# A change to a kernel

A Trainium2 kernel in Tile. Each change is traced through the code before it is run; then its result is given, and at the end why.

## The inputs

The reference program's inputs, by name, type and shape:

~~~text
r_user_embedding: float32 [1024, 128]
r_item_historical_embedding: float32 [1024, 100, 128]
r_item_embedding: float32 [1024, 128]
r_mask: int32 [1024, 100]
r_sequential_length: int32 [1024]
L0_rec_gru_Wih: float32 [384, 128]
L0_rec_gru_Whh: float32 [384, 128]
L0_rec_gru_bih: float32 [384]
L0_rec_gru_bhh: float32 [384]
L0_rec_att_W0: float32 [80, 512]
L0_rec_att_b0: float32 [80]
L0_rec_att_W1: float32 [40, 80]
L0_rec_att_b1: float32 [40]
L0_rec_att_W2: float32 [1, 40]
L0_rec_att_b2: float32 [1]
L0_rec_aug_Wr: float32 [128, 256]
L0_rec_aug_br: float32 [128]
L0_rec_aug_Wu: float32 [128, 256]
L0_rec_aug_bu: float32 [128]
L0_rec_aug_Wh: float32 [128, 256]
L0_rec_aug_bh: float32 [128]
L0_rec_ph_W0: float32 [200, 640]
L0_rec_ph_b0: float32 [200]
L0_rec_ph_W1: float32 [80, 200]
L0_rec_ph_b1: float32 [80]
L0_rec_ph_W2: float32 [1, 80]
L0_rec_ph_b2: float32 [1]
~~~

## The kernel

This version passes the check below.

~~~python
from contextlib import ExitStack
import concourse.bass as bass
import concourse.tile as tile
from concourse import mybir
from concourse.bass import ts
from concourse.masks import make_identity
from concourse._compat import with_exitstack
F32 = mybir.dt.float32
BF16 = mybir.dt.bfloat16
I32 = mybir.dt.int32
U8 = mybir.dt.uint8
AF = mybir.ActivationFunctionType
ALU = mybir.AluOpType
AX = mybir.AxisListType
PSUM = bass.MemoryType.PSUM
DRAM = bass.MemoryType.DRAM
P = 128
B = 1024
T = 100
HB = 512
NH = B // HB
NG = B // P
GH = HB // P
R = 32
KH = HB // R
NK = B // R
A0, A1 = 80, 40
M0, M1 = 200, 80
MC = 100
RB = (0, 64)
RX = (slice(0, 41), slice(64, 105))
F1 = (slice(0, 40), slice(64, 104))
SC = (40, 104)
F0 = (((slice(41, 121), slice(0, 80)),), ((slice(0, 64), slice(0, 64)), (slice(105, 121), slice(64, 80))))
RK = 121
ENDS = ((*range(8, 89, 8), 92, 96, 98, T), (*range(4, 93, 8), 96, 98, T))
G = 4
READ = [G] + [2 * G] * ((T - G) // (2 * G))
FIRST = [sum(READ[:q]) for q in range(len(READ))]
AHEAD = 2
GATHER = 70
EIGHTH, FALL = 8, 41
SPARE = (10, 40)
ROOM = [[EIGHTH * (HB + n) - FALL * t for t in range(T)] for n in SPARE]
WIDTHS = [[min(HB, 2 * -(-r // (2 * EIGHTH))) for r in room] for room in ROOM] + [[HB] * T]
@with_exitstack
def kernel_body(ctx: ExitStack, tc: tile.TileContext, a: dict, out: bass.AP):
    nc = tc.nc
    const = ctx.enter_context(tc.tile_pool(name="const", bufs=1))
    dram = ctx.enter_context(tc.tile_pool(name="dram", bufs=1, space=DRAM))
    keys_d = [dram.tile([NK * P, n * R], F32, name=f"keys_d{q}") for q, n in enumerate(READ)]
    mask_d = dram.tile([T, B], BF16, name="mask_d")
    inv_d = dram.tile([B, 2], I32, name="inv_d")
    over_d = dram.tile([1, 1], I32, name="over_d")
    att_d = [dram.tile([T, HB], F32, name=f"att_d{i}") for i in range(NH)]
    pooled_d = dram.tile([B, P], F32, name="pooled_d")
    rlen_d = dram.tile([NG, P], F32, name="rlen_d")
    part_d = dram.tile([B, M0], F32, name="part_d")
    def load(name, shape, src=None, dt=F32):
        t = const.tile(shape, dt, name=name)
        nc.sync.dma_start(out=t, in_=a[name] if src is None else src)
        return t
    ident = const.tile([P, P], F32, name="ident")
    item = const.tile([P, B], F32, name="item")
    hist = const.tile([P, B], F32, name="hist")
    pooled = const.tile([P, NK, R], F32, name="pooled")
    idx = const.tile([P, GH, NH * 2], I32, name="idx")
    idx_k = const.tile([P, KH, NH], I32, name="idx_k")
    h3 = [const.tile([P, HB], F32, name=f"h3_{i}") for i in range(NH)]
    mid = ctx.enter_context(tc.tile_pool(name="mid", bufs=2))
    later = {}
    def gather(dst, src, g, i):
        nc.gpsimd.indirect_dma_start(
            out=dst,
            out_offset=None,
            in_=src,
            in_offset=bass.IndirectOffsetOnAxis(ap=idx[:, g, 2 * i : 2 * i + 1], axis=0),
        )
    rows = {}
    def load_rows(q, i, width, tiles):
        n = READ[q]
        r = rows[q, i] = tiles.tile(
            [P, KH, n * R], F32, tag="once" if q == 0 else "rows", name="rows"
        )
        for k in range(-(-width // R)):
            nc.gpsimd.indirect_dma_start(
                out=r[:, k, :],
                out_offset=None,
                in_=keys_d[q],
                in_offset=bass.IndirectOffsetOnAxis(ap=idx_k[:, k, i : i + 1], axis=0),
            )
            yield
    def all_of(steps):
        for _ in steps:
            pass
    def gru_phase(pools):
        wih = const.tile([P, 3, P], F32, name="wih")
        nc.sync.dma_start(out=wih, in_=a["wih"])
        xp = pools.enter_context(tc.tile_pool(name="xp", bufs=8))
        x_first = xp.tile([P, HB], F32, name="x")
        nc.sync.dma_start(out=x_first, in_=a["hist_x"][0][:, :HB])
        bih = load("bih", [P, 3])
        bhh = load("bhh", [P, 3])
        x_second = xp.tile([P, HB], F32, name="x")
        nc.sync.dma_start(out=x_second, in_=a["hist_x"][0][:, HB:])
        whh = load("whh", [P, 3, P])
        pre = pools.enter_context(tc.tile_pool(name="pre", bufs=1))
        nc.sync.dma_start(out=item, in_=a["item"])
        w0 = load("w0", [P, 4, A0])
        make_identity(nc, ident)
        brz = const.tile([P, 2], F32, name="brz")
        nc.vector.tensor_add(brz, bih[:, 0:2], bhh[:, 0:2])
        wk, wkq, wq, w12, bm = [], [], [], [], []
        bx = const.tile([P, 1], F32, name="bx")
        for i in range(NH):
            for l, n in ((wk, "wk"), (wkq, "wkq"), (wq, "wq")):
                l.append(const.tile([P, P], F32, name=f"{n}{i}"))
                nc.gpsimd.memset(l[i], 0.0)
            w12.append(const.tile([P, A1 + 1], F32, name=f"w12_{i}"))
            nc.gpsimd.memset(w12[i], 0.0)
            bm.append(const.tile([P, 1], F32, name=f"bm{i}"))
            nc.gpsimd.memset(bm[i], 0.0)
            for f, s in F0[i]:
                nc.vector.tensor_add(wk[i][:, f], w0[:, 0, s], w0[:, 2, s])
                nc.vector.tensor_copy(wkq[i][:, f], w0[:, 3, s])
                nc.vector.tensor_sub(wq[i][:, f], w0[:, 1, s], w0[:, 2, s])
                nc.sync.dma_start(out=w12[i][f, :A1], in_=a["w1"][s, :])
                nc.sync.dma_start(out=bm[i][f, :], in_=a["b0"][s, :])
            nc.sync.dma_start(out=w12[i][F1[i], A1:], in_=a["w2"])
            nc.sync.dma_start(out=bx[F1[i], :], in_=a["b1"])
            nc.sync.dma_start(
                out=bx[SC[i] : SC[i] + 1, :], in_=a["b2"].partition_broadcast(1)
            )
        nc.gpsimd.memset(hist, 0.0)
        s_bs = []
        for j in range(2 * NH):
            s_bs.append(const.tile([P, HB], F32, name=f"s_b{j}"))
            nc.gpsimd.memset(s_bs[j], 0.0)
        q0 = pre.tile([P, B], F32, name="q0")
        hp = pools.enter_context(tc.tile_pool(name="hp", bufs=6))
        wp = pools.enter_context(tc.tile_pool(name="wp", bufs=2))
        sp = pools.enter_context(tc.tile_pool(name="sp", bufs=2))
        kp = pools.enter_context(tc.tile_pool(name="kp", bufs=8))
        ps = pools.enter_context(tc.tile_pool(name="ps", bufs=6, space=PSUM))
        pa = pools.enter_context(tc.tile_pool(name="pa", bufs=2, space=PSUM))
        for i in range(NH):
            pq = pa.tile([P, HB], F32, tag="a", name="pq")
            nc.tensor.matmul(
                pq, lhsT=wq[i], rhs=item[:, ts(i, HB)], start=True, stop=True
            )
            nc.scalar.activation(q0[:, ts(i, HB)], pq, AF.Identity, bias=bm[i])
        def load_later():
            mask_ti = mid.tile([T, B], I32, name="mask_ti", tag="once")
            nc.sync.dma_start(out=mask_ti, in_=a["mask_ti"])
            mask_tb = mid.tile([T, B], BF16, name="mask_tb", tag="once")
            nc.vector.tensor_copy(mask_tb, mask_ti)
            nc.sync.dma_start(out=mask_d, in_=mask_tb)
            yield
            on = pre.tile([P, NK, T], U8, name="on")
            later["on"] = on
            for i in reversed(range(NH)):
                mask_i = mid.tile([P, KH, T], I32, name="mask_i", tag="once")
                for p in range(0, P, R):
                    nc.sync.dma_start(
                        out=mask_i[p : p + R],
                        in_=a["mask"][ts(i, HB), :].rearrange("(k r) t -> r k t", r=R),
                    )
                nc.vector.tensor_scalar(
                    on[:, ts(i, KH), :], mask_i, 1.0, None, ALU.is_equal
                )
                yield
            len_i = pre.tile([P, NG], I32, name="len_i")
            nc.sync.dma_start(out=len_i, in_=a["len_i"].rearrange("(g p) -> p g", p=P))
            length = pre.tile([P, NG], F32, name="length")
            nc.vector.tensor_copy(length, len_i)
            step_i = pre.tile([P, T], I32, name="step_i")
            nc.gpsimd.iota(step_i, pattern=[[1, T]], base=0, channel_multiplier=0)
            step = pre.tile([P, T], F32, name="step")
            nc.vector.tensor_copy(step, step_i)
            alive = mid.tile([P, NG, T], F32, name="alive", tag="once")
            nc.vector.tensor_tensor(
                out=alive,
                in0=length.unsqueeze(2).to_broadcast([P, NG, T]),
                in1=step.unsqueeze(1).to_broadcast([P, NG, T]),
                op=ALU.is_gt,
            )
            rlen = pre.tile([P, NG], F32, name="rlen")
            nc.vector.reciprocal(rlen, length)
            nc.sync.dma_start(out=rlen_d.rearrange("g p -> p g"), in_=rlen)
            yield
            ones = pre.tile([P, 1], F32, name="ones")
            nc.vector.memset(ones, 1.0)
            count = pa.tile([1, T], F32, tag="a", name="count")
            for g in range(NG):
                nc.tensor.matmul(
                    count, lhsT=ones, rhs=alive[:, g, :], start=g == 0, stop=g == NG - 1
                )
            over = pre.tile([1, len(SPARE)], F32, name="over")
            for j, n in enumerate(SPARE):
                room_i = pre.tile([1, T], I32, name="room_i")
                nc.gpsimd.iota(
                    room_i,
                    pattern=[[-NH * FALL, T]],
                    base=NH * EIGHTH * (HB + n),
                    channel_multiplier=0,
                )
                room = pre.tile([1, T], F32, name="room")
                nc.vector.tensor_copy(room, room_i)
                nc.vector.scalar_tensor_tensor(
                    out=room,
                    in0=count,
                    scalar=float(EIGHTH),
                    in1=room,
                    op0=ALU.mult,
                    op1=ALU.is_gt,
                )
                nc.vector.tensor_reduce(over[:, j : j + 1], room, AX.X, ALU.max)
            nc.vector.tensor_add(over[:, 0:1], over[:, 0:1], over[:, 1:2])
            over_i = pre.tile([1, 1], I32, name="over_i")
            nc.vector.tensor_copy(over_i, over[:, 0:1])
            nc.sync.dma_start(out=over_d, in_=over_i)
            yield
            len_r = mid.tile([P, B], I32, name="len_r", tag="once")
            nc.sync.dma_start(out=len_r, in_=a["len_i"].partition_broadcast(P))
            order = mid.tile([P, B], F32, name="order", tag="once")
            nc.vector.tensor_copy(order, len_r)
            yield
            row = mid.tile([P, B], F32, name="row", tag="once")
            nc.gpsimd.iota(
                row,
                pattern=[[1, B]],
                base=0,
                channel_multiplier=0,
                allow_small_or_imprecise_dtypes=True,
            )
            nc.vector.scalar_tensor_tensor(
                out=order, in0=order, scalar=float(B), in1=row, op0=ALU.mult, op1=ALU.subtract
            )
            ids = pre.tile([P, NG, 2], I32, name="ids")
            nc.gpsimd.iota(ids[:, :, 0], pattern=[[P, NG]], base=0, channel_multiplier=1)
            own = pre.tile([P, NG], F32, name="own")
            nc.vector.tensor_copy(own, ids[:, :, 0])
            r3 = pre.tile([P, 1], F32, name="r3")
            quarter = pre.tile([P, 1], F32, name="quarter")
            nc.vector.memset(quarter, 0.0)
            for p in range(R, P, R):
                nc.vector.tensor_scalar(
                    r3, own[:, 0:1], float(p), float(R), ALU.is_ge, ALU.mult
                )
                nc.vector.tensor_add(quarter, quarter, r3)
            nc.vector.tensor_sub(r3, own[:, 0:1], quarter)
            nc.vector.tensor_scalar_mul(r3, r3, -3.0)
            place = pre.tile([P, NG], F32, name="place")
            nc.vector.tensor_scalar(
                place, own, float(P // R), r3, ALU.mult, ALU.add
            )
            nc.vector.tensor_copy(ids[:, :, 1], place)
            yield
            nc.vector.scalar_tensor_tensor(
                out=own, in0=length, scalar=float(B), in1=own, op0=ALU.mult, op1=ALU.subtract
            )
            yield
            rank = pre.tile([P, NG], F32, name="rank")
            rank_i = pre.tile([P, NG], I32, name="rank_i")
            for g in range(NG):
                above = mid.tile([P, B], F32, name="above", tag="once")
                nc.vector.tensor_scalar(
                    above, order, own[:, g : g + 1], None, ALU.is_gt
                )
                nc.vector.tensor_reduce(rank[:, g : g + 1], above, AX.X, ALU.add)
                yield
            nc.vector.tensor_copy(rank_i, rank)
            for g in range(NG):
                nc.gpsimd.indirect_dma_start(
                    out=inv_d,
                    out_offset=bass.IndirectOffsetOnAxis(ap=rank_i[:, g : g + 1], axis=0),
                    in_=ids[:, g, :],
                    in_offset=None,
                )
                yield
            nc.sync.dma_start(
                out=idx, in_=inv_d.rearrange("(g p i) o -> p g (i o)", p=P, i=NH)
            )
            place_i = pre.tile([P, KH, NH, 2], I32, name="place_i")
            for p in range(0, P, R):
                nc.sync.dma_start(
                    out=place_i[p : p + R],
                    in_=inv_d.rearrange("(k r i) o -> r k (i o)", r=R, i=NH),
                )
            nc.vector.tensor_scalar(idx_k, place_i[:, :, :, 1], quarter, None, ALU.add)
            yield
            len_k = pre.tile([P, NK], I32, name="len_k")
            for p in range(0, P, R):
                nc.sync.dma_start(
                    out=len_k[p : p + R], in_=a["len_i"].rearrange("(k r) -> r k", r=R)
                )
            last = pre.tile([P, NK], F32, name="last")
            nc.vector.tensor_copy(last, len_k)
            column = pre.tile([P, R], F32, name="column")
            nc.vector.tensor_scalar(column, step[:, :R], quarter, None, ALU.add)
            used = pre.tile([P, NK, R], U8, name="used")
            nc.vector.tensor_tensor(
                out=used,
                in0=last.unsqueeze(2).to_broadcast([P, NK, R]),
                in1=column.unsqueeze(1).to_broadcast([P, NK, R]),
                op=ALU.is_gt,
            )
            later["used"] = used
            yield
            for n, shape in (
                ("wr", [P, 2, P]),
                ("wu", [P, 2, P]),
                ("wh", [P, 2, P]),
                ("br", [P, 1]),
                ("bu", [P, 1]),
                ("bh", [P, 1]),
                ("m0", [P, 5, M0]),
                ("c0", [MC, M0 // MC]),
                ("m1", [MC, M0 // MC, M1]),
                ("c1", [M1, 1]),
                ("m2", [M1, 1]),
            ):
                later[n] = load(n, shape)
                yield
            later["c2"] = load("c2", [P, 1], a["c2"].rearrange("a b -> (a b)").partition_broadcast(P))
        class Half:
            def __init__(self, i):
                self.i = i
                self.cols = ts(i, HB)
                self.ks = ts(i, KH)
                self.h = {}
                self.mv = self.old = None
                self.block = 0
                self.top = self.den = None
                self.stages = []
                self.todo = []
                self.x = {0: x_second if i else x_first}
                self.m = {}
                self.kt = {}
                self.s_bs = s_bs[i::NH]
            def load(self, t, again=False):
                if t or again:
                    x = xp.tile([P, HB], F32, name="x")
                    nc.sync.dma_start(out=x, in_=a["hist_x"][t][:, self.cols])
                    self.x[t] = x
            def load_mask(self, t):
                m = xp.tile([P, HB], BF16, name="m")
                nc.sync.dma_start(
                    out=m, in_=mask_d[t, self.cols].partition_broadcast(P)
                )
                self.m[t] = m
            def history(self, t):
                acc = hist[:, self.cols]
                x, m = self.x.pop(t), self.m.pop(t)
                d = wp.tile([P, HB], F32, tag="kw", name="xm")
                nc.gpsimd.tensor_mul(d, x, m)
                nc.gpsimd.tensor_add(acc, acc, d)
            def gru(self, t):
                x = self.x[t]
                h = self.h[t - 1] if t else hist[:, self.cols]
                hn = hp.tile([P, HB], F32, tag="h", name="hn")
                self.h[t] = hn
                def gate(g, parts):
                    p = ps.tile([P, HB], F32, tag="g", name=f"ps{g}")
                    for j, (w, v) in enumerate(parts):
                        nc.tensor.matmul(
                            p,
                            lhsT=w[:, g, :],
                            rhs=v,
                            start=(j == 0),
                            stop=(j == len(parts) - 1),
                        )
                    return p
                both = ((wih, x), (whh, h)) if t else ((wih, x),)
                pr = gate(0, both)
                r = wp.tile([P, HB], F32, tag="r", name="r")
                nc.scalar.activation(r, pr, AF.Sigmoid, bias=brz[:, 0:1])
                if t:
                    ph = gate(2, ((whh, h),))
                pi = gate(2, ((wih, x),))
                pz = gate(1, both)
                nc.scalar.activation(pz, pz, AF.Sigmoid, bias=brz[:, 1:2])
                u = wp.tile([P, HB], F32, tag="u", name="u")
                if t:
                    nc.vector.scalar_tensor_tensor(
                        out=u,
                        in0=ph,
                        scalar=bhh[:, 2:3],
                        in1=r,
                        op0=ALU.add,
                        op1=ALU.mult,
                    )
                else:
                    nc.vector.tensor_scalar_mul(u, r, bhh[:, 2:3])
                nc.vector.tensor_add(pi, pi, u)
                nc.scalar.activation(pi, pi, AF.Tanh, bias=bih[:, 2:3])
                d = wp.tile([P, HB], F32, tag="d", name="d")
                nc.vector.tensor_sub(d, h, pi)
                nc.vector.tensor_mul(d, pz, d)
                nc.vector.tensor_add(hn, pi, d)
            def transpose(self, t):
                q, n = divmod(t, G)
                h = self.h.pop(t) if t < T - 1 else self.h[t]
                if n == 0:
                    self.kt[q] = kp.tile([P, KH, G, R], F32, name="kt")
                kt = self.kt[q]
                nc.vector.transpose(kt[:, :, n, :], h.rearrange("p (k r) -> p k r", r=R))
                if n == G - 1:
                    row, part = divmod(q + 1, 2) if q else (0, 0)
                    nc.sync.dma_start(
                        out=keys_d[row].rearrange("(k p) m -> p k m", p=P)[
                            :, self.ks, ts(part, G * R)
                        ],
                        in_=kt.rearrange("p k n c -> p k (n c)"),
                    )
            def attend(self, t):
                i = self.i
                mv = wp.tile([P, HB], F32, name="mv", bufs=4)
                self.old, self.mv = self.mv, mv
                if t == T:
                    nc.gpsimd.memset(mv, 0.0)
                if t >= T:
                    return
                h = self.h[t]
                kq = wp.tile([P, HB], F32, name="kq")
                nc.vector.tensor_mul(kq, h, item[:, self.cols])
                p = pa.tile([P, HB], F32, tag="a", name="pm")
                nc.tensor.matmul(p, lhsT=wk[i], rhs=h, start=True, stop=False)
                nc.tensor.matmul(p, lhsT=wkq[i], rhs=kq, start=False, stop=True)
                f = wp.tile([P, HB], F32, name="f")
                nc.vector.tensor_add(f, p, q0[:, self.cols])
                nc.scalar.activation(mv, f, AF.Relu)
            def score(self, t):
                s = t - 2
                if s < 0:
                    return
                ends = ENDS[self.i]
                b0 = ends[self.block - 1] if self.block else 0
                s_b = self.s_bs[self.block % 2]
                nc.sync.dma_start(
                    out=s_b.rearrange("(p r) f -> p r f", r=R)[:, s - b0, :],
                    in_=self.mv[SC[self.i] : SC[self.i] + 1, :]
                    .unsqueeze(1)
                    .to_broadcast([1, P // R, HB]),
                )
                if s == ends[self.block] - 1:
                    self.softmax()
            def softmax(self):
                ends, j = ENDS[self.i], self.block
                b0, b1 = (ends[j - 1] if j else 0), ends[j]
                n, last = b1 - b0, b1 == T
                rows = n + (1 if j else 0)
                on = later["on"][:, self.ks, b0:b1]
                s_b, top_old, den_old = self.s_bs[j % 2], self.top, self.den
                e = sp.tile([P, KH, 2 * G + 1], F32, name="e", bufs=6)
                top = sp.tile([P, KH], F32, name="top", bufs=5)
                den = sp.tile([P, KH], F32, name="den", bufs=5)
                self.top, self.den = top, den
                self.block += 1
                def scores():
                    pt = pa.tile([P, KH, R], F32, tag="a", name="pt")
                    nc.vector.transpose(pt, s_b.rearrange("p (k r) -> p k r", r=R))
                    nc.vector.tensor_mul(e[:, :, :n], pt[:, :, :n], on)
                    nc.vector.tensor_reduce(top, e[:, :, :n], AX.X, ALU.max)
                    if j:
                        nc.vector.tensor_max(top, top, top_old)
                        nc.vector.tensor_sub(e[:, :, n], top_old, top)
                    nc.vector.tensor_sub(
                        e[:, :, :n],
                        e[:, :, :n],
                        top.unsqueeze(2).to_broadcast([P, KH, n]),
                    )
                    nc.scalar.activation(e[:, :, :rows], e[:, :, :rows], AF.Exp)
                def sums():
                    nc.vector.tensor_mul(e[:, :, :n], e[:, :, :n], on)
                    nc.vector.tensor_reduce(den, e[:, :, :n], AX.X, ALU.add)
                    if j:
                        old = sp.tile([P, KH], F32, name="old")
                        nc.vector.tensor_mul(old, den_old, e[:, :, n])
                        nc.vector.tensor_add(den, den, old)
                    if last:
                        nc.vector.reciprocal(den, den)
                    if j:
                        self.todo.append((e, n, None))
                    self.todo += [(e, t - b0, t) for t in range(b0, b1)]
                self.stages += [scores, sums]
            def stage(self):
                if self.stages:
                    self.stages.pop(0)()
            def pool(self, count, eng):
                while count and self.todo:
                    e, n, t = self.todo.pop(0)
                    if t is None:
                        eng.tensor_mul(
                            pooled[:, self.ks, :],
                            pooled[:, self.ks, :],
                            e[:, :, n].unsqueeze(2).to_broadcast([P, KH, R]),
                        )
                        continue
                    count -= 1
                    acc = pooled[:, self.ks, :]
                    k = self.kt[t // G][:, :, t % G, :]
                    w = e[:, :, n].unsqueeze(2).to_broadcast([P, KH, R])
                    if t == 0:
                        eng.tensor_mul(acc, k, w)
                    else:
                        d = wp.tile([P, KH, R], F32, name="kw")
                        eng.tensor_mul(d, k, w)
                        eng.tensor_add(acc, acc, d)
                    if t % G == G - 1:
                        del self.kt[t // G]
            def weights(self):
                used = later["used"][:, self.ks, :]
                att = hp.tile([P, KH, R], F32, tag="h", name="att")
                nc.vector.tensor_mul(
                    att, used, self.den.unsqueeze(2).to_broadcast([P, KH, R])
                )
                nc.vector.tensor_mul(att, att, pooled[:, self.ks, :])
                to = pooled_d[self.cols, :].rearrange("(k r) (p c) -> p r k c", r=R, c=R)
                for p in range(P // R):
                    (nc.scalar if p % 2 else nc.sync).dma_start(
                        out=to[p], in_=att[p * R : (p + 1) * R]
                    )
            def features(self):
                cols = self.cols
                rlen = xp.tile([P, HB], F32, tag="x", name="rlen")
                nc.sync.dma_start(
                    out=rlen,
                    in_=rlen_d.rearrange("g p -> (g p)")[cols].partition_broadcast(P),
                )
                nc.gpsimd.tensor_mul(hist[:, cols], hist[:, cols], rlen)
                cross = xp.tile([P, HB], F32, tag="x", name="cross")
                nc.gpsimd.tensor_mul(cross, item[:, cols], hist[:, cols])
                user = xp.tile([P, HB], F32, tag="x", name="user")
                nc.sync.dma_start(out=user, in_=a["user"][:, cols])
                part = kp.tile([P, GH, M0], F32, tag="kt", name="part")
                for g in range(GH):
                    b = slice(self.i * HB + g * P, self.i * HB + (g + 1) * P)
                    comb = (user[:, ts(g, P)], item[:, b], hist[:, b], cross[:, ts(g, P)])
                    p = ps.tile([P, M0], F32, tag="g", name="pf")
                    for c, v in enumerate(comb):
                        nc.tensor.matmul(
                            p,
                            lhsT=v,
                            rhs=later["m0"][:, c, :],
                            start=(c == 0),
                            stop=(c == len(comb) - 1),
                        )
                    nc.scalar.copy(part[:, g, :], p)
                nc.sync.dma_start(
                    out=part_d[cols, :].rearrange("(g p) f -> p g f", p=P), in_=part
                )
        def sort_weights(i):
            r = xp.tile([P, GH, P], F32, tag="x", name="att_r")
            p = ps.tile([P, HB], F32, tag="g", name="pw")
            for g in range(GH):
                gather(r[:, g, :], pooled_d, g, i)
                nc.tensor.transpose(p[:, ts(g, P)], r[:, g, :], ident)
            att = hp.tile([P, HB], F32, tag="h", name="att_t")
            nc.vector.tensor_copy(att, p)
            nc.sync.dma_start(out=att_d[i], in_=att[:T, :])
            first = ps.tile([P, HB], F32, tag="g", name="first")
            nc.tensor.matmul(
                first,
                lhsT=ident[:, 0:1].to_broadcast([P, P]),
                rhs=att,
                start=True,
                stop=True,
            )
            nc.scalar.copy(h3[i], first)
        halves = [Half(i) for i in range(NH)]
        def attend_more(t):
            if t:
                p = pa.tile([P, HB], F32, tag="a", name="px")
                for half in halves:
                    i = half.i
                    nc.tensor.matmul(
                        p[RX[i], :],
                        lhsT=w12[i][:RK, :],
                        rhs=half.old[:RK, :],
                        start=True,
                        stop=True,
                    )
                for half in halves:
                    r = RX[half.i]
                    nc.scalar.activation(half.mv[r, :], p[r, :], AF.Relu, bias=bx[r, :])
            for half in halves:
                half.score(t)
        rest = None
        early = [load_rows(0, i, HB, mid) for i in range(NH)]
        late = 6
        for s in range(T):
            if s == 2:
                rest = load_later()
            if rest is not None:
                next(rest, None)
            for half in halves:
                for n in range(AHEAD, 0, -1) if s == 0 else (AHEAD,):
                    if s + n < T:
                        half.load(s + n)
                        if s + n >= late:
                            half.load_mask(s + n)
                half.gru(s)
                if s:
                    half.attend(s - 1)
                    half.transpose(s - 1)
                if s and half.i:
                    attend_more(s - 1)
                half.stage()
                n, odd = divmod(s - 2 * late, 2)
                if 0 <= n < late and not odd:
                    half.load(n, again=True)
                    half.load_mask(n)
                if s >= late:
                    half.history(s)
                else:
                    half.x.pop(s)
                if 0 <= n < late and odd:
                    half.history(n)
                half.pool(2, nc.gpsimd)
                if s >= GATHER:
                    next(early[half.i], None)
        for half in halves:
            half.attend(T - 1)
            half.transpose(T - 1)
        attend_more(T - 1)
        for half in halves:
            while half.stages:
                half.stage()
        halves[0].pool(T, nc.gpsimd)
        halves[1].pool(T, nc.vector)
        for t in (T, T + 1):
            for half in halves:
                half.attend(t)
            attend_more(t)
        for half in halves:
            while half.stages:
                half.stage()
            half.pool(T, nc.vector)
            half.weights()
        for half in halves:
            half.features()
        for i in range(NH):
            sort_weights(i)
    def augru_phase(pools, widths):
        wp = pools.enter_context(tc.tile_pool(name="wp3", bufs=3))
        sp = pools.enter_context(tc.tile_pool(name="sp3", bufs=2))
        kp = pools.enter_context(tc.tile_pool(name="kp3", bufs=4))
        ps = pools.enter_context(tc.tile_pool(name="ps3", bufs=8, space=PSUM))
        wr, wu, wh = later["wr"], later["wu"], later["wh"]
        keys, att = {}, {(0, i): h3[i] for i in range(NH)}
        def load_att(t, i):
            w = widths[t]
            at = wp.tile([P, HB], F32, name="at", bufs=6)
            nc.sync.dma_start(
                out=at[:, :w], in_=att_d[i][t, :w].partition_broadcast(P)
            )
            att[t, i] = at
        def load_key(t, i):
            q = max(j for j, first in enumerate(FIRST) if first <= t)
            w = -(-widths[t] // R)
            k = wp.tile([P, KH, R], F32, name="k3", bufs=6)
            nc.vector.transpose(
                k[:, :w, :], rows[q, i][:, :w, ts(t - FIRST[q], R)]
            )
            k = k.rearrange("p k r -> p (k r)")
            keys[t, i] = k
        def step(t, i):
            w = widths[t]
            k, at, h = keys.pop((t, i))[:, :w], att.pop((t, i))[:, :w], h3[i][:, :w]
            def gate(m, v, name):
                p = ps.tile([P, HB], F32, tag="g", name=name)[:, :w]
                nc.tensor.matmul(p, lhsT=m[:, 1, :], rhs=k, start=True, stop=v is None)
                if v is not None:
                    nc.tensor.matmul(p, lhsT=m[:, 0, :], rhs=v, start=False, stop=True)
                return p
            r = None
            if t:
                pr = gate(wr, h, "pr")
                r = wp.tile([P, HB], F32, name="r3")[:, :w]
                nc.scalar.activation(pr, pr, AF.Sigmoid, bias=later["br"])
                nc.vector.tensor_mul(r, h, pr)
            pu = gate(wu, h if t else None, "pu")
            nc.scalar.activation(pu, pu, AF.Sigmoid, bias=later["bu"])
            u = wp.tile([P, HB], F32, name="u3")[:, :w]
            nc.vector.tensor_mul(u, pu, at)
            ph = gate(wh, r, "ph")
            nc.scalar.activation(ph, ph, AF.Tanh, bias=later["bh"])
            if t:
                nc.vector.tensor_sub(ph, ph, h)
                nc.vector.tensor_mul(ph, u, ph)
                nc.vector.tensor_add(h, h, ph)
            else:
                nc.vector.tensor_mul(h, u, ph)
        def predict(g, i):
            m0, m1 = later["m0"], later["m1"]
            part = sp.tile([P, M0], F32, name="part3")
            gather(part, part_d, g, i)
            f0 = sp.tile([MC, M0 // MC, P], F32, name="f0")
            for j in range(M0 // MC):
                p0 = ps.tile([MC, P], F32, tag="g", name="p0")
                nc.tensor.matmul(
                    p0, lhsT=part[:, ts(j, MC)], rhs=ident, start=True, stop=False
                )
                nc.tensor.matmul(
                    p0,
                    lhsT=m0[:, 4, ts(j, MC)],
                    rhs=h3[i][:, ts(g, P)],
                    start=False,
                    stop=True,
                )
                nc.scalar.activation(
                    f0[:, j, :], p0, AF.Sigmoid, bias=later["c0"][:, j : j + 1]
                )
            p1 = ps.tile([M1, P], F32, tag="g", name="p1")
            for j in range(M0 // MC):
                nc.tensor.matmul(
                    p1,
                    lhsT=m1[:, j, :],
                    rhs=f0[:, j, :],
                    start=(j == 0),
                    stop=(j == M0 // MC - 1),
                )
            f1 = sp.tile([M1, P], F32, name="f1")
            nc.scalar.activation(f1, p1, AF.Sigmoid, bias=later["c1"])
            p2 = ps.tile([P, 1], F32, tag="g", name="p2")
            nc.tensor.matmul(p2, lhsT=f1, rhs=later["m2"], start=True, stop=True)
            y = sp.tile([P, 1], F32, name="y")
            nc.scalar.activation(y, p2, AF.Sigmoid, bias=later["c2"])
            nc.gpsimd.indirect_dma_start(
                out=out.rearrange("(b o) -> b o", o=1),
                out_offset=bass.IndirectOffsetOnAxis(ap=idx[:, g, 2 * i : 2 * i + 1], axis=0),
                in_=y,
                in_offset=None,
            )
        def load_group(q):
            for i in range(NH):
                all_of(load_rows(q, i, widths[FIRST[q]], kp))
        load_group(1)
        for t in range(2):
            for i in range(NH):
                load_key(t, i)
        for i in range(NH):
            load_att(1, i)
        for t in range(T):
            if t in FIRST[1:-1]:
                load_group(FIRST.index(t) + 1)
            for i in range(NH):
                if t + 2 < T:
                    load_att(t + 2, i)
                step(t, i)
                if t + 2 < T:
                    load_key(t + 2, i)
            left = widths[t + 1] if t + 1 < T else 0
            for g in range(GH):
                if left <= g * P < widths[t]:
                    for i in range(NH):
                        predict(g, i)
    with ExitStack() as pools:
        gru_phase(pools)
    def augru(widths):
        with ExitStack() as pools:
            augru_phase(pools, widths)
    over = nc.values_load(over_d, min_val=0, max_val=len(SPARE))
    with tc.If(over < 1) as fits:
        augru(WIDTHS[0])
    with fits.Else():
        with tc.If(over < 2) as fits:
            augru(WIDTHS[1])
        with fits.Else():
            augru(WIDTHS[2])
def _laid_out(np, r):
    def blocks(w, k):
        return w.reshape(w.shape[0], k, -1).transpose(2, 1, 0)
    def gates(w):
        return w.reshape(3, P, P).transpose(2, 0, 1)
    w = {k[len("L0_rec_") :]: v for k, v in r.items() if k.startswith("L0_rec_")}
    d = {
        "hist_x": r["r_item_historical_embedding"].transpose(1, 2, 0),
        "user": r["r_user_embedding"].T,
        "item": r["r_item_embedding"].T,
        "mask": r["r_mask"],
        "mask_ti": r["r_mask"].T,
        "len_i": r["r_sequential_length"],
        "wih": gates(w["gru_Wih"]),
        "whh": gates(w["gru_Whh"]),
        "bih": w["gru_bih"].reshape(3, P).T,
        "bhh": w["gru_bhh"].reshape(3, P).T,
        "w0": blocks(w["att_W0"], 4),
        "b0": w["att_b0"].reshape(A0, 1),
        "w1": w["att_W1"].T,
        "b1": w["att_b1"].reshape(A1, 1),
        "w2": w["att_W2"].T,
        "b2": w["att_b2"],
        "wr": blocks(w["aug_Wr"], 2),
        "wu": blocks(w["aug_Wu"], 2),
        "wh": blocks(w["aug_Wh"], 2),
        "br": w["aug_br"].reshape(P, 1),
        "bu": w["aug_bu"].reshape(P, 1),
        "bh": w["aug_bh"].reshape(P, 1),
        "m0": blocks(w["ph_W0"], 5),
        "c0": w["ph_b0"].reshape(M0 // MC, MC).T,
        "m1": blocks(w["ph_W1"], M0 // MC),
        "c1": w["ph_b1"].reshape(M1, 1),
        "m2": w["ph_W2"].T,
        "c2": w["ph_b2"].reshape(1, 1),
    }
    return {k: np.ascontiguousarray(v) for k, v in d.items()}
def kernel(**inputs):
    import numpy as _np
    import concourse.bacc as _bacc
    import concourse.tile as _tile
    from concourse import mybir as _mybir
    from concourse.bass_utils import run_bass_kernel_spmd as _run
    nc = _bacc.Bacc("TRN2", target_bir_lowering=False, num_devices=1)
    arrays, args = {}, {}
    laid = _laid_out(_np, {k: _np.asarray(v) for k, v in inputs.items()})
    for name, v in laid.items():
        arrays[f"in_{name}"] = v
        args[name] = nc.dram_tensor(
            f"in_{name}", v.shape, _mybir.dt.from_np(v.dtype), kind="ExternalInput"
        ).ap()
    out = nc.dram_tensor("out_0", (B,), F32, kind="ExternalOutput").ap()
    with _tile.TileContext(nc) as tc:
        kernel_body(tc, args, out)
    r = _run(nc, [arrays], core_ids=[0])
    return r.results[0]["out_0"]
~~~

## The check

Each version is built for the chip and then run in the instruction-level simulator with its race detector on. The run must end, and the outputs must be finite and agree with the reference within bounds. A version can fail by a data race, a semaphore race, a deadlock, NaN or inf, wrong values, a read of memory that it has not written, or a refusal by the build. The simulator fills memory that was never written with NaN and refuses most reads of bytes that still belong to an earlier tile. Tile gives a tile its slot at its first write; tiles of one tag take their slots in the order in which the code first writes them, while other ready work may be reordered; a deadlock over slots is found when the kernel is built.

## Change 1, to the kernel above

~~~diff
--- before.py
+++ after.py
@@ -35,8 +35,11 @@
 RK = 121
 ENDS = ((*range(8, 89, 8), 92, 96, 98, T), (*range(4, 93, 8), 96, 98, T))
 G = 4
-READ = [G] + [2 * G] * ((T - G) // (2 * G))
+WHOLE = 2
+READ = [G] * WHOLE + [2 * G] * ((T - WHOLE * G) // (2 * G))
+READ += [T - sum(READ)] * (sum(READ) < T)
 FIRST = [sum(READ[:q]) for q in range(len(READ))]
+RATE = 2
 AHEAD = 2
 GATHER = 70
 EIGHTH, FALL = 8, 41
@@ -48,7 +51,10 @@
     nc = tc.nc
     const = ctx.enter_context(tc.tile_pool(name="const", bufs=1))
     dram = ctx.enter_context(tc.tile_pool(name="dram", bufs=1, space=DRAM))
-    keys_d = [dram.tile([NK * P, n * R], F32, name=f"keys_d{q}") for q, n in enumerate(READ)]
+    keys_d = [
+        dram.tile([B, n * P] if q < WHOLE else [NK * P, n * R], F32, name=f"keys_d{q}")
+        for q, n in enumerate(READ)
+    ]
     mask_d = dram.tile([T, B], BF16, name="mask_d")
     inv_d = dram.tile([B, 2], I32, name="inv_d")
     over_d = dram.tile([1, 1], I32, name="over_d")
@@ -79,9 +85,14 @@
     rows = {}
     def load_rows(q, i, width, tiles):
         n = READ[q]
-        r = rows[q, i] = tiles.tile(
-            [P, KH, n * R], F32, tag="once" if q == 0 else "rows", name="rows"
-        )
+        if q < WHOLE:
+            tag = "whole" if q else "once"
+            r = rows[q, i] = tiles.tile([P, GH, n * P], F32, tag=tag, name="rows")
+            for g in range(GH):
+                gather(r[:, g, :], keys_d[q], g, i)
+                yield
+            return
+        r = rows[q, i] = tiles.tile([P, KH, n * R], F32, tag="rows", name="rows")
         for k in range(-(-width // R)):
             nc.gpsimd.indirect_dma_start(
                 out=r[:, k, :],
@@ -265,9 +276,14 @@
             for g in range(NG):
                 above = mid.tile([P, B], F32, name="above", tag="once")
                 nc.vector.tensor_scalar(
-                    above, order, own[:, g : g + 1], None, ALU.is_gt
-                )
-                nc.vector.tensor_reduce(rank[:, g : g + 1], above, AX.X, ALU.add)
+                    above,
+                    order,
+                    own[:, g : g + 1],
+                    0.0,
+                    ALU.is_gt,
+                    ALU.add,
+                    accum_out=rank[:, g : g + 1],
+                )
                 yield
             nc.vector.tensor_copy(rank_i, rank)
             for g in range(NG):
@@ -405,10 +421,18 @@
                     self.kt[q] = kp.tile([P, KH, G, R], F32, name="kt")
                 kt = self.kt[q]
                 nc.vector.transpose(kt[:, :, n, :], h.rearrange("p (k r) -> p k r", r=R))
-                if n == G - 1:
-                    row, part = divmod(q + 1, 2) if q else (0, 0)
+                if q < WHOLE:
+                    to = keys_d[q][self.cols, :].rearrange(
+                        "(k r) (n a c) -> n a r k c", r=R, n=G, c=R
+                    )
+                    for p in range(P // R):
+                        nc.sync.dma_start(
+                            out=to[n, p], in_=kt[p * R : (p + 1) * R, :, n, :]
+                        )
+                elif n == G - 1:
+                    row, part = divmod(q - WHOLE, 2)
                     nc.sync.dma_start(
-                        out=keys_d[row].rearrange("(k p) m -> p k m", p=P)[
+                        out=keys_d[WHOLE + row].rearrange("(k p) m -> p k m", p=P)[
                             :, self.ks, ts(part, G * R)
                         ],
                         in_=kt.rearrange("p k n c -> p k (n c)"),
@@ -437,7 +461,7 @@
                 ends = ENDS[self.i]
                 b0 = ends[self.block - 1] if self.block else 0
                 s_b = self.s_bs[self.block % 2]
-                nc.sync.dma_start(
+                nc.scalar.dma_start(
                     out=s_b.rearrange("(p r) f -> p r f", r=R)[:, s - b0, :],
                     in_=self.mv[SC[self.i] : SC[self.i] + 1, :]
                     .unsqueeze(1)
@@ -518,9 +542,7 @@
                 nc.vector.tensor_mul(att, att, pooled[:, self.ks, :])
                 to = pooled_d[self.cols, :].rearrange("(k r) (p c) -> p r k c", r=R, c=R)
                 for p in range(P // R):
-                    (nc.scalar if p % 2 else nc.sync).dma_start(
-                        out=to[p], in_=att[p * R : (p + 1) * R]
-                    )
+                    nc.sync.dma_start(out=to[p], in_=att[p * R : (p + 1) * R])
             def features(self):
                 cols = self.cols
                 rlen = xp.tile([P, HB], F32, tag="x", name="rlen")
@@ -550,24 +572,6 @@
                 nc.sync.dma_start(
                     out=part_d[cols, :].rearrange("(g p) f -> p g f", p=P), in_=part
                 )
-        def sort_weights(i):
-            r = xp.tile([P, GH, P], F32, tag="x", name="att_r")
-            p = ps.tile([P, HB], F32, tag="g", name="pw")
-            for g in range(GH):
-                gather(r[:, g, :], pooled_d, g, i)
-                nc.tensor.transpose(p[:, ts(g, P)], r[:, g, :], ident)
-            att = hp.tile([P, HB], F32, tag="h", name="att_t")
-            nc.vector.tensor_copy(att, p)
-            nc.sync.dma_start(out=att_d[i], in_=att[:T, :])
-            first = ps.tile([P, HB], F32, tag="g", name="first")
-            nc.tensor.matmul(
-                first,
-                lhsT=ident[:, 0:1].to_broadcast([P, P]),
-                rhs=att,
-                start=True,
-                stop=True,
-            )
-            nc.scalar.copy(h3[i], first)
         halves = [Half(i) for i in range(NH)]
         def attend_more(t):
             if t:
@@ -640,15 +644,40 @@
             half.weights()
         for half in halves:
             half.features()
-        for i in range(NH):
-            sort_weights(i)
     def augru_phase(pools, widths):
         wp = pools.enter_context(tc.tile_pool(name="wp3", bufs=3))
         sp = pools.enter_context(tc.tile_pool(name="sp3", bufs=2))
         kp = pools.enter_context(tc.tile_pool(name="kp3", bufs=4))
         ps = pools.enter_context(tc.tile_pool(name="ps3", bufs=8, space=PSUM))
         wr, wu, wh = later["wr"], later["wu"], later["wh"]
-        keys, att = {}, {(0, i): h3[i] for i in range(NH)}
+        keys, att = {}, {}
+        def first_step(i):
+            k = keys.pop((0, i))
+            gates = []
+            for n, f in (("u", AF.Sigmoid), ("h", AF.Tanh)):
+                p = ps.tile([P, HB], F32, tag="g", name=f"p{n}")
+                nc.tensor.matmul(p, lhsT=later["w" + n][:, 1, :], rhs=k, start=True, stop=True)
+                nc.scalar.activation(p, p, f, bias=later["b" + n])
+                gates.append(p)
+            return gates
+        def sort_weights(i):
+            r = wp.tile([P, GH, P], F32, name="att_r", bufs=2)
+            p = ps.tile([P, HB], F32, tag="g", name="pw")
+            for g in range(GH):
+                gather(r[:, g, :], pooled_d, g, i)
+                nc.tensor.transpose(p[:, ts(g, P)], r[:, g, :], ident)
+            rows_t = wp.tile([P, HB], F32, name="att_t", bufs=2)
+            nc.vector.tensor_copy(rows_t, p)
+            nc.sync.dma_start(out=att_d[i], in_=rows_t[:T, :])
+            first = ps.tile([P, HB], F32, tag="g", name="first")
+            nc.tensor.matmul(
+                first,
+                lhsT=ident[:, 0:1].to_broadcast([P, P]),
+                rhs=rows_t,
+                start=True,
+                stop=True,
+            )
+            nc.scalar.copy(h3[i], first)
         def load_att(t, i):
             w = widths[t]
             at = wp.tile([P, HB], F32, name="at", bufs=6)
@@ -658,40 +687,40 @@
             att[t, i] = at
         def load_key(t, i):
             q = max(j for j, first in enumerate(FIRST) if first <= t)
-            w = -(-widths[t] // R)
-            k = wp.tile([P, KH, R], F32, name="k3", bufs=6)
-            nc.vector.transpose(
-                k[:, :w, :], rows[q, i][:, :w, ts(t - FIRST[q], R)]
-            )
-            k = k.rearrange("p k r -> p (k r)")
+            w, n, r = widths[t], t - FIRST[q], rows[q, i]
+            k = wp.tile([P, HB], F32, name="k3", bufs=6)
+            if q < WHOLE:
+                p = ps.tile([P, HB], F32, tag="g", name="pk3")
+                for g in range(-(-w // P)):
+                    nc.tensor.transpose(p[:, ts(g, P)], r[:, g, ts(n, P)], ident)
+                nc.scalar.copy(k[:, :w], p[:, :w])
+            else:
+                w = -(-w // R)
+                nc.vector.transpose(
+                    k.rearrange("p (k r) -> p k r", r=R)[:, :w, :], r[:, :w, ts(n, R)]
+                )
             keys[t, i] = k
         def step(t, i):
             w = widths[t]
             k, at, h = keys.pop((t, i))[:, :w], att.pop((t, i))[:, :w], h3[i][:, :w]
             def gate(m, v, name):
                 p = ps.tile([P, HB], F32, tag="g", name=name)[:, :w]
-                nc.tensor.matmul(p, lhsT=m[:, 1, :], rhs=k, start=True, stop=v is None)
-                if v is not None:
-                    nc.tensor.matmul(p, lhsT=m[:, 0, :], rhs=v, start=False, stop=True)
+                nc.tensor.matmul(p, lhsT=m[:, 1, :], rhs=k, start=True, stop=False)
+                nc.tensor.matmul(p, lhsT=m[:, 0, :], rhs=v, start=False, stop=True)
                 return p
-            r = None
-            if t:
-                pr = gate(wr, h, "pr")
-                r = wp.tile([P, HB], F32, name="r3")[:, :w]
-                nc.scalar.activation(pr, pr, AF.Sigmoid, bias=later["br"])
-                nc.vector.tensor_mul(r, h, pr)
-            pu = gate(wu, h if t else None, "pu")
+            pr = gate(wr, h, "pr")
+            r = wp.tile([P, HB], F32, name="r3")[:, :w]
+            nc.scalar.activation(pr, pr, AF.Sigmoid, bias=later["br"])
+            nc.vector.tensor_mul(r, h, pr)
+            pu = gate(wu, h, "pu")
             nc.scalar.activation(pu, pu, AF.Sigmoid, bias=later["bu"])
             u = wp.tile([P, HB], F32, name="u3")[:, :w]
             nc.vector.tensor_mul(u, pu, at)
             ph = gate(wh, r, "ph")
             nc.scalar.activation(ph, ph, AF.Tanh, bias=later["bh"])
-            if t:
-                nc.vector.tensor_sub(ph, ph, h)
-                nc.vector.tensor_mul(ph, u, ph)
-                nc.vector.tensor_add(h, h, ph)
-            else:
-                nc.vector.tensor_mul(h, u, ph)
+            nc.vector.tensor_sub(ph, ph, h)
+            nc.vector.tensor_mul(ph, u, ph)
+            nc.vector.tensor_add(h, h, ph)
         def predict(g, i):
             m0, m1 = later["m0"], later["m1"]
             part = sp.tile([P, M0], F32, name="part3")
@@ -733,24 +762,37 @@
                 in_=y,
                 in_offset=None,
             )
-        def load_group(q):
+        def gathers(q):
             for i in range(NH):
-                all_of(load_rows(q, i, widths[FIRST[q]], kp))
-        load_group(1)
-        for t in range(2):
-            for i in range(NH):
-                load_key(t, i)
+                yield from load_rows(q, i, widths[FIRST[q]], kp)
         for i in range(NH):
+            load_key(0, i)
+        gates = [first_step(i) for i in range(NH)]
+        for i in range(NH):
+            sort_weights(i)
+        all_of(gathers(1))
+        ahead = gathers(2)
+        for i in range(NH):
+            load_key(1, i)
             load_att(1, i)
         for t in range(T):
-            if t in FIRST[1:-1]:
-                load_group(FIRST.index(t) + 1)
+            if t in FIRST[2:-1]:
+                all_of(ahead)
+                ahead = gathers(FIRST.index(t) + 1)
             for i in range(NH):
                 if t + 2 < T:
                     load_att(t + 2, i)
-                step(t, i)
-                if t + 2 < T:
-                    load_key(t + 2, i)
+                if t:
+                    step(t, i)
+                else:
+                    pu, ph = gates[i]
+                    u = wp.tile([P, HB], F32, name="u3")
+                    nc.vector.tensor_mul(u, pu, h3[i])
+                    nc.vector.tensor_mul(h3[i], u, ph)
+                if 1 < t + 1 < T:
+                    load_key(t + 1, i)
+                for _ in range(RATE):
+                    next(ahead, None)
             left = widths[t + 1] if t + 1 < T else 0
             for g in range(GH):
                 if left <= g * P < widths[t]:
~~~

### Trace

1. Hunks in order.
- Constants: `WHOLE = 2`, new `READ`, `FIRST`, `RATE = 2`.
- `keys_d[0..1]` become `[B, 4*P]`; the rest stay `[NK*P, n*R]`.
- `load_rows`: q<2 gathers `[P, GH, n*P]` rows through `idx`; tags "once" (mid) and "whole" (kp3).
- Rank: one `tensor_scalar` with `accum_out=rank[:, g:g+1]` replaces the reduce.
- `transpose`: q<2 stores four DMAs per step; q≥2 goes to `keys_d[WHOLE + row]`.
- `score` DMA moves to `nc.scalar`; `weights` DMAs all go on `nc.sync`.
- `sort_weights` moves to the AUGRU phase (wp3 tags att_r, att_t; ps3 tag "g").
- New `first_step` holds two "g" PSUM tiles per half.
- `load_key`: PE transposes into `pk3` for q<2; `step` loses its t=0 branches.
- Schedule: `gathers` generator, `ahead`, keys loaded one step ahead, t=0 done inline.

2. Constants. `READ = [4,4] + [8]*((100-8)//8 = 11)` sums to 96, so `[4]` is appended: 14 groups. `FIRST = [0,4,8,16,...,88,96]`. In `transpose`, q=2 gives row 0 part 0, so `keys_d[2]` columns 0:128; q=3 gives part 1; q=23 gives `divmod(21,2) = (10,1)`, `keys_d[12]`; q=24 gives `(11,0)`, `keys_d[13]`, which is 4*32 = 128 wide and fully written by part 0. Every group is covered and in bounds.

3. Layout of the whole groups. `kt[a*32+r, k, n, c]` is the 32×32 block transpose of h, so it holds feature a*32+c of batch row k*32+r. `to[n, p]` is `r k c` at row `k*32+r`, column `n*128 + a*32 + c`, shape [32,16,32], equal to `kt[p*R:(p+1)*R, :, n, :]`. Row b thus holds 128 features per step. The partition stays in dim 0 on the SBUF side. `gather` uses `idx[:, g, 2i]`, the batch id from `ids[:, :, 0]`, of sorted rank (g*128+p)*2+i. After `nc.tensor.transpose`, column g*128+p matches the other path's column k*32+r, rank (k*32+r)*2+i. The two layouts agree.

4. Are the early gathers complete and ordered after their sources? `early` is advanced for s = 70..99, 30 calls, and needs 4. `keys_d[0]` is written by `transpose(0..3)` at s = 1..4, both halves. `idx` is written in `load_later`, whose yields before it number 1+2+1+1+1+1+1+8+8 = 24, so near s = 26. The "once" tile is 4*512*4 = 8 KiB, as before (16*128*4). Closed.

5. Rank through the accumulator. The values of `above` are 0 or 1, and the accumulate op is `ALU.add`, so `rank[:, g]` would be the count of larger keys, at most 1023, exact in fp32. The Trainium skill, "VectorE: DVE Perf Modes", says that an op that also writes out its accumulator is two instructions, the main one and an accumulator read; `rank` is F32, so the int32 refusal does not apply. The builder's definition of `accum_out` is not printed. `above` now has a writer and no reader; its "once" slot is released after the write, and `order` stays in the other slot until g = 7. With `row` released before, two slots suffice. No fault shown by the printed lines.

6. Queue moves. `score` reads `self.mv` row 40 or 104, written by the ScalarE activation in `attend_more`, and writes `s_b`; both are tiles whose dependencies Tile tracks with its own semaphores, and no manual wait is removed. A plain same-dtype copy is legal from the ACT queue. `weights` keeps the same four disjoint destinations `to[p]`.

7. Can tag "g" (8 slots) lock at the start? First writes in order: pk3(0,0), pk3(0,1), pu0, ph0, pu1, ph1, pw0, first0, pw1, first1, pk3(1,0), pk3(1,1). The four gate tiles are held until t = 0's multiplies, which need `h3[i]` from `nc.scalar.copy(h3[i], first)`. The ninth tile, pw1, needs a release: pk3(0,0) goes after its `scalar.copy`, which waits on nothing later. pw0 goes after `tensor_copy`, first0 after its copy. Four slots cycle freely. No cycle.

8. PSUM contents. `pk3` is [128,512] fp32, one 2 KiB bank; each transpose writes 128 disjoint columns and nothing accumulates. The Trainium skill, "PSUM — Partial Sum Buffer", states that several transposes packed in one bank are fine for that reason. The copy reads `p[:, :w]` with ceil(w/128) blocks written. For t = 7, SPARE 10: room 4176-287 = 3889, width 2*ceil(3889/16) = 488, four blocks. For t = 0: room 4176, width min(512, 522) = 512, so `first_step` reads a fully written `k`. The inline `tensor_mul(u, pu, h3[i])` and `tensor_mul(h3[i], u, ph)` each take one PSUM input, and they reproduce the removed `else` branch with `at = h3[i]`.

9. Generator timing. A key read before its gather is traced would read unwritten rows.
- Before the loop: group 1 fully gathered; `ahead = gathers(2)`.
- t = 0..7: 8*2*2 = 32 calls; group 2 has ceil(widths[8]/32) per half, 482 → 16, or 512 → 16, total 32. Half 0 is done after t = 3. `load_key(8, 0)` is at t = 7, i = 0, after 28 calls: `rows[2,0]` is complete. `load_key(8, 1)` comes after 30 calls: half 1 has only chunks 0..13, because the two `next` calls follow `load_key` in the body.

10. Following that. At t = 7, i = 1 the calls made are 7*4 + 2 = 30, of which 16 are half 0 and 14 are half 1. `load_key(8, 1)` has `w = -(-w // R)`. Widths[8]: SPARE 10 gives 4176-328 = 3848, ceil(3848/16) = 241, 482, so 16 chunks; SPARE 40 gives 4416-328 = 4088, 256, 512, 16 chunks; the third branch has 512. In all three, `nc.vector.transpose(..., r[:, :w, ts(n, R)])` reads chunks 14 and 15 of `rows[2,1]`, whose gathers are traced only afterwards, in `for _ in range(RATE): next(ahead, None)`. `all_of(ahead)` at `t in FIRST[2:-1]` comes at t = 8, one step too late for a key loaded at t+1. Tile orders the later gathers behind the read. The tile already has its slot from chunk 0, and chunks 14–15 were never written under it. The read happens whichever branch runs.

11. Later groups. Group 3 starts at t = 8 and is read at t = 15, i = 1 after 30 calls. Widths[16], SPARE 10: 3520/16 = 220, 440, 14 chunks, 28 calls, in time; SPARE 40: 470, 15 chunks, 30 calls, just in time; the full-width branch is short again by 2. The last group starts at t = 88 and is read at t = 95 likewise.

12. Slots and space. Tag "rows" has 4 slots for two groups of two halves; group 4 waits for `rows[2,0]`, last read at t = 14, traced earlier. kp3 adds 4*8 KiB for "whole" to 64 KiB, wp3 adds 8 KiB; the AUGRU phase stays near 170 KiB with const and mid, under the limit.

13. Weighing. The build shows no lock or overflow. The accumulator form in step 5 is the only earlier risk and shows no fault. The fault in step 10 is certain in every branch: the transpose for key (8, 1) reads bytes that its tile never wrote. Those bytes are in a pool opened after the GRU pools closed, so they most likely belong to an earlier tile and the read is refused before NaN could spread. The forecast is a read of unwritten or stale memory.

Verdict before the run: it reads memory that it has not written, or goes out of bounds (chance of passing: 3 in 100).

### Result

The version read memory that it had not written, or went out of bounds.

~~~text
RuntimeError: Attempt to read data for sbuf tensor rows_10659 (id: 2528) accessed memory that's potentially conflicting with
  - kt_9792 (line 421, id: 2385)
~~~

## Trying a fix

Steps 9 and 10 found this. `rows_10659` is likely `rows[2,1]`, whose chunks 14 and 15 still belong to `kt_9792`, allocated at line 421 in the GRU phase. The repair must issue both gathers before `load_key`, which also covers the full-width shortage of step 11.

~~~diff
--- before.py
+++ after.py
@@ -790,8 +790,8 @@
                     nc.vector.tensor_mul(u, pu, h3[i])
                     nc.vector.tensor_mul(h3[i], u, ph)
+                for _ in range(RATE):
+                    next(ahead, None)
                 if 1 < t + 1 < T:
                     load_key(t + 1, i)
-                for _ in range(RATE):
-                    next(ahead, None)
             left = widths[t + 1] if t + 1 < T else 0
             for g in range(GH):
~~~

With the swap, 30 calls precede `load_key(8, 0)` and 32 precede `load_key(8, 1)`; a group needs at most 16 per half, so every later group is complete too. Slots stay safe: group 4 first writes at t = 16, after the last read of group 2 at t = 14. Space is unchanged. The remaining risk is a fault hidden until now, such as the meaning of `accum_out` or a race. Chance of passing: 88 in 100.

The patched version passed the check.

The run bears out that the gathers of every chunk that `load_key` reads must be traced before it, and the swap is one way to do that; the patched version was not run on a chip. The patch cures the fault and keeps the spread gathers, the one-step key lead and `RATE`. It gives up only the chance to trace each key's transpose before that iteration's two gathers. The same swap fills the later groups at full width, which no run tested alone. That the tile is `rows[2,1]` remains likely.

## Why change 1 failed

The rule comes from the code and from how Tile orders work: a read waits for writes traced before it, so a gather traced after the read cannot fill the bytes for it. In the original kernel `load_group` traced each group after group 0 whole, through `all_of`, before any of its keys was read; group 0 was gathered by the `early` generators in the GRU phase.

On a chip the stale bytes would become the step-8 keys from column 448 of half 1, giving wrong values for rows longer than 8 (not run). The patched order leaves no spare call where a half has 16 chunks.

The trace in hindsight. Steps 9 and 10 decided it, and their counts hold. Step 12 is false in "stays near 170 KiB": const about 40, mid 16, wp3 44, sp3 about 5 and kp3 96 sum to about 200 KiB, still under the limit. Step 5 rested on the unprinted definition of `accum_out`; the patched version keeps that line and passed, which settles it for the simulator only. Step 13 guessed that the bytes belonged to an earlier tile, and the message bears that out.

To carry over. When a prefetch is spread over a loop by `next()` calls, count the calls traced before the first read of each tile, for the last half and the widest branch. Check also whether the draining `all_of` comes before a read made one step ahead.
